# A change to a kernel

A Trainium2 kernel in Tile. Each change is traced through the code before it is run; then its result is given, and at the end why.

## The inputs

The reference program's inputs, by name, type and shape:

~~~text
x: float32 [16, 1024, 64]
adj: float32 [16, 1024, 1024]
nodemask: bool [16, 1024]
L0_gnn_t: float32 []
L0_gnn_W1: float32 [128, 64]
L0_gnn_b1: float32 [64]
L0_gnn_W2: float32 [64, 64]
L0_gnn_b2: float32 [64]
L0_gnn_E1: float32 [128, 64]
L0_gnn_be1: float32 [64]
L0_gnn_E2: float32 [64, 1]
L0_gnn_be2: float32 [1]
L1_gnn_W1: float32 [64, 128]
L1_gnn_b1: float32 [128]
L1_gnn_W2: float32 [128, 64]
L1_gnn_b2: float32 [64]
~~~

## The kernel

This version passes the check below. Parts that the changes do not touch are left out, as marked.

~~~python
import functools
from contextlib import ExitStack
import numpy as np
import concourse.bass as bass
import concourse.tile as tile
from concourse import mybir
from concourse.ap import dram_disjoint_views
from concourse._compat import with_exitstack
F32 = mybir.dt.float32
F16 = mybir.dt.float16
BF16 = mybir.dt.bfloat16
I32 = mybir.dt.int32
# ... lines 13 to 19 left out
P = 128
N = 1024
NT = N // P
C = 64
H1 = 128
Q = 32
S = 32
CG = 4
WB = 11
NW = 3
HALF = 512
EPS = 1e-5
TAU_WEIGHTS = (0.25, 0.5, 0.25)
_CONSTS = {}
# ... lines 34 to 41 left out
def constants():
    p = np.arange(P)[:, None]
    m = np.arange(P)[None, :]
    same = p // Q == m // Q
# ... lines 46 to 61 left out
    sel = np.broadcast_to(N * (k == t) + 1.0 * (k == NT + t), (P, NT, P))
    put("sel", sel.reshape(P, NT * P))
    return out
OVERHEAD = 145.0
def merge_exchange(n):
    layers = []
    top = 1 << max(0, (n - 1).bit_length() - 1)
# ... lines 69 to 77 left out
    live, out = set(need), []
    for layer in reversed(layers):
        kept = [(a, b, a in live, b in live) for a, b in layer if a in live or b in live]
        for a, b, _, _ in kept:
# ... lines 82 to 86 left out
def grids(indices):
    left, out = set(indices), []
    while left:
# ... lines 90 to 110 left out
        _, n1, s1, m2, s2 = best
# ... lines 112 to 123 left out
    for kind in (("max", "min") if policy == 2 else ("min", "max")):
# ... lines 125 to 129 left out
    at = list(at)
# ... lines 131 to 143 left out
def network(n, inner):
# ... lines 145 to 149 left out
        for cost, at, ops in beam:
# ... lines 151 to 156 left out
    _, at, ops = min(beam, key=lambda v: v[0] + OVERHEAD * len(stretches(v[1], need)))
    return ops, stretches(at, need), len(need)
G = 4
ROWS = N + 1
W = C + 2
NX = N // 2 + W
BIG = 1e30
CAPS = {1: 14, 2: 10, 3: 8, 4: 7, 5: 6, 6: 5, 7: 3}
CLASSES = ((0, 8, 156, 16), (8, 8, 60, 16), (16, 16, 40, 8), (32, 32, 28, 4), (64, 64, 20, 2))
LIMITS = ((0, 156), (8, 60), (16, 40), (32, 28), (64, 20)) + tuple(
# ... lines 167 to 172 stand in the diff
class Board:
    def __init__(self):
        self.free = dict.fromkeys("VATGS", 0.0)
        self.written, self.read = {}, {}
        self.mark = 0.0
        self.moved = 0.0
        self.table = None
class Engine:
    def __init__(self, engine, key, board):
        self.engine, self.key, self.board = engine, key, board
# ... lines 183 to 250 left out
class Job:
    def __init__(self, gen, bias):
        self.gen, self.bias = gen, bias
        self.engine, self.gate, self.ready, self.over = "V", None, 0.0, False
def run_jobs(board, jobs):
    while not all(j.over for j in jobs):
# ... lines 257 to 265 left out
        before, board.mark = j.ready, 0.0
# ... lines 267 to 271 left out
        j.ready = board.mark
        engine, more = said if isinstance(said, tuple) else (said, None)
        if more is None and (engine or "V") != j.engine:
            j.ready += HOP
        j.engine = engine or "V"
# ... lines 277 to 282 left out
        for i in jobs:
            if i.gate and i.gate():
                i.gate = None
                i.ready = max(board.mark, before, i.ready)
def sparse(ctx, tc, x, adj, nodemask, w1a, b1a, w2a, b2a, w1b, b1b, w2b, b2b, consts, out,
           flag):
    nc = tc.nc
    B = x.shape[0]
    board = Board()
    V, A, T, GP, SY = (Engine(e, k, board) for e, k in zip(
        (nc.vector, nc.scalar, nc.tensor, nc.gpsimd, nc.sync), "VATGS"))
# ... lines 294 to 299 stand in the diff
        return psum.tile([P, N], F32, tag="bank2", name=name, bufs=1)
    ident = cp.tile([P, P], F32, name="s_ident")
    SY.dma_start(ident, consts[:, slice(*_CONSTS["ident"])])
# ... lines 303 to 323 stand in the diff
    def repeated(t, n):
        return t.unsqueeze(1).to_broadcast([C, n, C])
    four = cp.tile([4, 4], F16, name="s_four")
    V.tensor_copy(four, ident[:4, :4])
    half_ident = cp.tile([P, P], F32, name="s_half_ident")
# ... lines 329 to 339 stand in the diff
    SY.dma_start(w1b_sb, w1b)
    b1b_sb = cp.tile([H1, 1], F32, name="s_b1b")
    SY.dma_start(b1b_sb, b1b.rearrange("(c o) -> c o", o=1))
    w2b_sb = cp.tile([H1, C], F32, name="s_w2b")
# ... lines 344 to 350 stand in the diff
        V.tensor_copy(sel.rearrange("k t p -> k (t p)"), sel_f)
        off_diag = pool.tile([P, P], F16, name="off_diag")
        V.tensor_scalar(off_diag, ident, -1.0, 1.0, op0=ALU.mult, op1=ALU.add)
        V.tensor_tensor(desc[:, N - P:N], desc[:, N - P:N], off_diag, op=ALU.mult)
        mask_u8 = pool.tile([P, P], U8, name="mask_u8")
        SY.dma_start(mask_u8, nodemask.rearrange("b (t p) -> (b t) p", p=P))
# ... lines 357 to 360 left out
        V.memset(info, 0.0)
        V.tensor_copy(info[:, :, :, 1], pm[:, :P].rearrange("p (b t) -> p b t", t=NT))
        for t in range(NT):
            V.memset(info[:, :, t, 3], float(t * P))
        for b in range(B):
# ... lines 366 to 373 stand in the diff
    SY.dma_start(table.rearrange("(b n) w -> b n w", n=ROWS)[:, N, :], none)
    for b in range(G, B):
        A.dma_start(table[b * ROWS:b * ROWS + N, :].rearrange("(t p) w -> p t w", p=P), rows)
    tables = dram_disjoint_views(table, B // G)
    early = [dram.tile([ROWS, W], F32, name=f"early{b}") for b in range(G)]
    for t in early:
        SY.dma_start(t[N:ROWS, :], none[0:1, :])
    hub_scores = [dram.tile([B * n, NX], F32, name=f"hub_scores{c}")
                  for c, (_, n, _, _) in enumerate(CLASSES)]
    hub_infos = [dram.tile([B * n, HI], F32, name=f"hub_infos{c}")
                 for c, (_, n, _, _) in enumerate(CLASSES)]
    score_rows = [dram.tile([N, NX], F32, name=f"score_rows{b}") for b in range(B)]
    own_rows = [dram.tile([N, W], F32, name=f"own_rows{b}") for b in range(B)]
    writes = B * (NT - 1) + sum(B * n // P for _, n, _, _ in CLASSES)
    outs = iter(dram_disjoint_views(out, writes))
    def layernorm(pool, src, dst):
        K = src.shape[1]
        mean = pool.tile([P, K], F32, tag="ln_mean", name="ln_mean")
        V.tensor_reduce(mean, src, axis=AX.X, op=ALU.add)
        V.tensor_scalar(mean, mean, 1.0 / C, None, op0=ALU.mult)
        V.tensor_tensor(src, src, mean.unsqueeze(2).to_broadcast([P, K, C]), op=ALU.subtract)
# ... lines 395 to 398 left out
        V.tensor_reduce(var, dst, axis=AX.X, op=ALU.add)
# ... lines 400 to 404 left out
        y = pool.tile([P, K], F32, tag="ln_y", name="ln_y")
        V.reciprocal(y, e)
        V.tensor_tensor(e, y, y, op=ALU.mult)
        V.tensor_tensor(e, e, var, op=ALU.mult)
# ... lines 409 to 417 stand in the diff
                yield "S", lambda b=b: done["pre"] > b - 3
            inputs[b] = pool.tile([P, NT, C], F32, tag="x_sb", name="x_sb", bufs=3)
            if b:
                SY.dma_start(inputs[b], x[b].rearrange("(t p) c -> p t c", p=P))
            for t in range(NT):
                i = b * NT + t
                if i > 5:
                    yield "S", lambda i=i: min(done["score"], done["turn"] // 2 * 2) > i - 6
                tiles[i] = pool.tile([P, N], F32, tag="a_sb", name="a_sb", bufs=6)
# ... lines 427 to 430 left out
    def score_tiles(pool):
        for b in range(B):
            for t in range(NT):
                i = b * NT + t
                yield "V", lambda i=i: i in tiles and min(done["sign"], done["store"]) > i - 4
                yield "V", tiles[i]
                score = scores[i] = pool.tile([P, N], F16, tag="score", name="score", bufs=4)
                V.scalar_tensor_tensor(score, tiles[i], 0.0,
                                       desc[:, N - P - t * P:2 * N - P - t * P],
                                       op0=ALU.is_gt, op1=ALU.mult)
                done["score"] += 1
    def sign_tiles(pool):
        for i in range(B * NT):
            b, t = divmod(i, NT)
            yield "A", lambda i=i: done["score"] > i
            junk = pool.tile([P, N], BF16, tag="junk", name="junk")
            A.activation(junk, scores[i], AF.Sign, accum_out=counts[:, b, t:t + 1])
            done["sign"] += 1
    def store_tiles():
        for i in range(B * NT):
            b, t = divmod(i, NT)
            yield "S", lambda i=i: done["score"] > i
            SY.dma_start(score_rows[b][t * P:(t + 1) * P, :N // 2], scores[i].bitcast(F32))
            done["store"] += 1
    def turn_tiles(pool):
        for i in range(B * NT):
            first, hh = i // 2 * 2, i % 2
            yield "T", lambda i=i, first=first: first + 1 in tiles and done["message"] > i - 4
            yield "T", tiles[first + 1]
            aT = turned[i] = pool.tile([P, NT // 2, 2, P], F32, tag="aT", name="aT", bufs=4)
            pts = []
            for n in range(2):
                pt = bank("pt", "pt", 2)
                for kk in range(NT // 2):
                    jt = hh * (NT // 2) + kk
                    T.transpose(pt[:, kk * P:(kk + 1) * P],
                                tiles[first + n][:, jt * P:(jt + 1) * P], ident)
                pts.append(pt)
            yield "A"
            for n in range(2):
                A.copy(aT[:, :, n, :], pts[n].rearrange("p (a b) -> p a b", b=P))
            done["turn"] += 1
            yield "T", 0
    def message_tiles(pool):
        for b in range(B):
            for h in range(2):
                pn = bank("pn", "pn", 2)
                for k in range(NT // 2):
                    i = b * NT + h * (NT // 2) + k
                    yield "T", lambda i=i: done["turn"] > i
                    if k % 2 == 0:
                        for n in range(2):
                            T.transpose(pn[:C, (k + n) * P:(k + n + 1) * P],
                                        inputs[b][:, h * (NT // 2) + k + n, :], ident)
                    cols = slice(k // 2 * 2 * P, (k // 2 + 1) * 2 * P)
                    for kk in range(NT // 2):
                        jt = k % 2 * (NT // 2) + kk
                        T.matmul(pn[C:, cols], inputs[b][:, jt, :],
                                 turned[i][:, kk].rearrange("p n q -> p (n q)"),
                                 start=(jt == 0), stop=(jt == NT - 1))
                    done["message"] += 1
                if h == 0:
                    yield "A", lambda b=b: done["mlp"] >= b
                    nodes[b] = pool.tile([P, N], F32, tag="node", name="node")
                else:
                    yield "A"
                A.copy(nodes[b][:, h * HALF:(h + 1) * HALF], pn)
                nodes[b, h] = True
    def layer0(pool):
        for b in range(B):
            yield "T", lambda b=b: done["message"] >= (b + 1) * NT and (b, 1) in nodes
            node = nodes[b]
            pre = pool.tile([P, NT, C], F32, tag="pre", name="pre")
# ... lines 504 to 530 left out
            SY.dma_start(tables[b // G][b * ROWS:b * ROWS + N, :]
                         .rearrange("(t p) w -> p t w", p=P), rows)
            done["rows"] += 1
    def places(pool):
        for b in range(B):
            gi = b // G
            if b % G == 0:
                if gi > 3:
# ... lines 539 to 546 stand in the diff
            nkey = pool.tile([P, NT], F32, tag="nkey", name="nkey", bufs=2)
            V.scalar_tensor_tensor(nkey, m, -float(N), rev, op0=ALU.mult, op1=ALU.subtract)
            V.tensor_copy(info[:, b, :, 2], m)
            yield "A"
            krow = pool.tile([2 * NT, P], F16, tag="krow", name="krow", bufs=2)
# ... lines 552 to 557 left out
            place = pool.tile([P, NT], F32, tag="place", name="place", bufs=2)
# ... lines 559 to 574 left out
            turn4 = pool.tile([4, N], F16, tag="turn4", name="turn4")
# ... lines 576 to 579 left out
                T.matmul(pi[:, s * 4:s * 4 + 4], turn4[:, s * P:(s + 1) * P], four, start=True,
                         stop=True)
            yield "A"
# ... lines 583 to 629 stand in the diff
        V.scalar_tensor_tensor(gate, inf[:, 0:2, 2], 10.0, inf[:, 0:2, 1],
                               op0=ALU.is_gt, op1=ALU.mult)
        half = pool.tile([P, 2], I32, tag="half", name="half")
        V.tensor_scalar(half, inf[:, 0:2, 2], 1.0, None, op0=ALU.add)
        V.tensor_scalar(half, half, 1, None, op0=ALU.arith_shift_right)
        step = pool.tile([P, 2], F32, tag="step", name="step")
        V.tensor_tensor(step, half, gate, op=ALU.mult)
        at = pool.tile([P, 2, 2], F32, tag="at", name="at")
# ... lines 638 to 641 left out
        nb = pool.tile([P, N], F16, tag="nb", name="nb")
        V.tensor_scalar(nb, hub, 0.0, None, op0=ALU.is_gt)
        cnt = pool.tile([P, N], F16, tag="cnt", name="cnt")
        V.tensor_tensor_scan(cnt, nb, nb, 0.0, op0=ALU.add, op1=ALU.max)
        yield
# ... lines 647 to 654 stand in the diff
                                   op0=ALU.is_equal, op1=ALU.mult,
                                   accum_out=gone[:, 1, k:k + 1])
        for k in range(2):
            V.scalar_tensor_tensor(first, first, gone[:, 1, k:k + 1], first,
                                   op0=ALU.not_equal, op1=ALU.mult)
        removes = pool.tile([P, 2, 2], F32, tag="removes", name="removes", bufs=2)
        V.scalar_tensor_tensor(removes, gone, -1.0, top[:, 0:2].unsqueeze(2).to_broadcast([P, 2, 2]),
                               op0=ALU.mult, op1=ALU.add)
        places = [(mine, b * ROWS)] + ([(early[b], 0)] if b < G else [])
        at_row = pool.tile([P, 2, 2], I32, tag="at_row", name="at_row", bufs=2)
# ... lines 665 to 673 stand in the diff
                    out=where.rearrange("n (q k) -> (n q) k", k=2),
                    out_offset=bass.IndirectOffsetOnAxis(ap=at_row[:, n, s:s + 1], axis=0),
                    in_=removes[:, s, :], in_offset=None)
        yield
        has = pool.tile([P, 2, 2], F32, tag="has", name="has")
        V.tensor_scalar(has, gone, 0.0, None, op0=ALU.is_gt)
        own = grp.tile([P, 2], F32, tag=f"own{g}", name="own")
        V.tensor_tensor(own, has[:, :, 0], has[:, :, 1], op=ALU.add)
        hinf = pool.tile([P, HI], F32, tag="hinf", name="hinf", bufs=2)
        V.memset(hinf[:, 7:8], float(b * ROWS))
        V.memset(hinf[:, 8:], float(b * N))
        V.tensor_copy(hinf[:, 0:3], inf[:, 0, 0:3])
        V.tensor_copy(hinf[:, 3:4], own[:, 0:1])
        V.tensor_copy(hinf[:, 4:6], gone[:, 0, :])
# ... lines 688 to 701 stand in the diff
        full = [P, D, K, 2]
        hit = pool.tile(full, F32, tag="hit", name="hit")
        V.tensor_tensor(hit, X[:, :, :, C:], u["ids"].unsqueeze(1).unsqueeze(3).to_broadcast(full),
                        op=ALU.is_equal)
        fill = pool.tile([P, D, K], F32, tag="fill", name="fill")
        V.tensor_tensor(fill, hit[:, :, :, 0], hit[:, :, :, 1], op=ALU.add)
        V.tensor_scalar(fill, fill, BIG, None, op0=ALU.mult)
        last = pool.tile([P, K], F32, tag="last", name="last")
# ... lines 710 to 726 left out
        for d in range(1, D):
            for k in range(K):
                A.activation(X[:, d, k, :C], X[:, d, k, :C], AF.Identity, bias=fill[:, d, k:k + 1])
# ... lines 730 to 733 left out
        A.activation(near3, near3, AF.Relu, bias=1.0, scale=-1.0)
        u["sortable"] = True
        yield "V"
# ... lines 737 to 748 stand in the diff
            if n1 > 1:
                dims.append([s1 * inner, n1])
            if n2 > 1:
                dims.append([s2 * inner, n2])
            return bass.AP(tensor=t.tensor, offset=t.offset + a0 * inner,
                           ap=dims + [[1, inner]])
        for kind, sa, sb, d, so, (a0, n1, s1, n2, s2) in network(D, inner)[0]:
            to = a0 if kind == "min" else a0 + d
            V.tensor_tensor(wires(so, to, n1, s1, n2, s2), wires(sa, a0, n1, s1, n2, s2),
                            wires(sb, a0 + d, n1, s1, n2, s2),
                            op=ALU.min if kind == "min" else ALU.max)
            yield "V", 0
# ... lines 761 to 766 left out
    def finish(pool, u, tag, n):
        bufs, xs, wt = u["bufs"], u["xs"], u["wt"]
        _, D, K, _ = bufs[0].shape
        _, runs, need = network(D, K * W)
        yield from take(tag, "A")
        ps = bank("pa", tag, n)
        sums = ps[:, :K * C].rearrange("p (k c) -> p k c", c=C)
        wires = [bufs[i][:, d, :, :C] for d0, d1, i in runs for d in range(d0, d1)]
        T.matmul(sums, ident, xs, start=True, stop=False)
# ... lines 776 to 785 left out
        held[tag] = False
# ... lines 787 to 793 left out
        held[tag] = False
# ... lines 795 to 800 left out
        held[tag] = False
        yield from take(tag, "T")
        py = bank("py", tag, n)
        py3 = py[:, :K * C].rearrange("p (k c) -> p k c", c=C)
        T.matmul(py3, ones, repeated(b2b_sb, K), start=True, stop=False)
# ... lines 806 to 809 left out
        pre = pool.tile([P, K, C], F32, tag="pre1", name="pre1")
        V.tensor_tensor(pre, py3, u["mask"].unsqueeze(2).to_broadcast([P, K, C]), op=ALU.mult)
        held[tag] = False
        V.tensor_tensor(pre, pre, xs, op=ALU.add)
# ... lines 814 to 816 left out
        for k in range(K):
            GP.indirect_dma_start(
                out=next(outs).rearrange("b n c -> (b n) c"),
                out_offset=bass.IndirectOffsetOnAxis(ap=u["out_index"][k], axis=0),
                in_=y[:, k, :], in_offset=None)
    def hub_lists(pool, c, tiles, tag="hub_sc"):
        _, n, cap, graphs = CLASSES[c]
        K = len(tiles)
# ... lines 825 to 831 stand in the diff
            sc = pool.tile([P, N], F16, tag=tag, name="hub_sc", bufs=1)
            SY.dma_start(sc.bitcast(F32), hub_scores[c][rows, :N // 2])
            SY.dma_start(hinf[:, k, :], hub_infos[c][rows, :])
            yield "V", sc
            ls = pool.tile([P, rounds * 8], F16, tag="hub_list", name="hub_list")
            for r in range(rounds):
                V.max(ls[:, r * 8:r * 8 + 8], sc)
                if r < rounds - 1:
                    V.match_replace(sc, ls[:, r * 8:r * 8 + 8], sc, 0.0)
                yield
            for q in range(2):
                V.scalar_tensor_tensor(ls, ls, hinf[:, k, 4 + q:5 + q], ls,
                                       op0=ALU.not_equal, op1=ALU.mult)
            lw = pool.tile([P, rounds * 8], F32, tag="hub_lw", name="hub_lw")
            V.tensor_scalar(lw, ls, -1.0, hinf[:, k, 6:7], op0=ALU.mult, op1=ALU.add)
            V.tensor_scalar(index[:, k], lw, float(N), hinf[:, k, 7:8], op0=ALU.min,
                            op1=ALU.add)
            V.tensor_tensor(out_index[:, k:k + 1], hinf[:, k, 0:1], hinf[:, k, 8:9], op=ALU.add)
        return dict(ids=hinf[:, :, 0], degree=hinf[:, :, 2], index=[index[:, k] for k in range(K)],
# ... lines 851 to 866 stand in the diff
            for d in range(1, D):
                GP.indirect_dma_start(out=X[:, d, k, :], out_offset=None, in_=src[k],
                                      in_offset=bass.IndirectOffsetOnAxis(
                                          ap=u["index"][k][:, d - 1:d], axis=0))
                n += 1
                if n % 3 == 0:
                    yield "G", 0
    def check_limits(pool):
        n = len(LIMITS)
        m = counts[:, :, :NT]
        many = pool.tile([P, n, B, NT], F32, tag="X0", name="many")
        for k, (_, most) in enumerate(LIMITS):
            V.tensor_scalar(many[:, k], m, float(most), None, op0=ALU.is_gt)
        sums = pool.tile([P, n, B], F32, name="sums")
        V.tensor_reduce(sums, many, axis=AX.X, op=ALU.add)
        total = bank("total", "pn", 2)
        full = pool.tile([P, P], F32, name="full")
        V.memset(full, 1.0)
        T.matmul(total[:, :n * B], full, sums.rearrange("p k b -> p (k b)"), start=True, stop=True)
        for k, (slots, _) in enumerate(LIMITS):
            V.tensor_scalar(sums[:, k, :], total[:, k * B:(k + 1) * B], float(slots), None,
                            op0=ALU.is_gt)
# ... lines 889 to 895 stand in the diff
    for gi in range(groups):
        for gs in ((0, 1), (2, 3)) if gi == 0 else ((0, 1, 2, 3),):
            for s in range(1, NT):
                parts = (gs[:2], gs[2:]) if s == 1 and len(gs) > 2 else (gs,)
                plan += [(gi, None, (s, part)) for part in parts]
                if gi == groups - 1 and s == 2:
                    plan += [(groups, 2, [tl]) for tl in range(B // CLASSES[2][3])]
        for c in (4, 3):
            per = G // CLASSES[c][3]
            plan.append((gi, c, [gi * per + k for k in range(per)]))
# ... lines 906 to 915 stand in the diff
        for n, i in enumerate(hubs):
            gi, c, what = plan[i]
            yield "S", lambda gi=gi: done["lists"] >= min((gi + 1) * G, B)
            if n > 1:
                yield "S", lambda n=n: done["fetch"] > hubs[n - 2]
            if n > 3:
                yield "S", lambda n=n: done["unit"] > hubs[n - 4]
            units[i] = yield from hub_lists(pool, c, what)
# ... lines 924 to 930 stand in the diff
            if i >= XBUFS:
                yield "G", lambda i=i: done["free"] > i - XBUFS
# ... lines 933 to 939 stand in the diff
            yield "V", lambda i=i: done["fetch"] > i
            if i > 3:
                yield "V", lambda i=i: done["unit"] > i - 4
            yield "V", units[i]["X"]
            yield from prepare(pool, units[i])
            done["prepare"] += 1
    def sorts(pool):
        for i in range(len(plan)):
            yield "V", lambda i=i: "sortable" in units.get(i, ())
# ... lines 949 to 955 stand in the diff
            yield "A", lambda i=i: min(done["sort"], done["prepare"]) > i
            def released():
                done["free"] += 1
# ... lines 959 to 1011 stand in the diff
    ctx: ExitStack,
    tc: tile.TileContext,
    x: bass.AP,
    adj: bass.AP,
    nodemask: bass.AP,
    w1a: bass.AP,
    b1a: bass.AP,
    w2a: bass.AP,
# ... lines 1020 to 1026 left out
):
    nc = tc.nc
    B = x.shape[0]
    V, A, T = nc.vector, nc.scalar, nc.tensor
    cp = ctx.enter_context(tc.tile_pool(name="cp", bufs=1))
    psum = ctx.enter_context(tc.tile_pool(name="psum", bufs=6, space=PSUM))
    psum_agg = ctx.enter_context(tc.tile_pool(name="psum_agg", bufs=1, space=PSUM))
    dram = ctx.enter_context(tc.tile_pool(name="dram", bufs=2, space=DRAM))
# ... lines 1035 to 1039 left out
    cf = cp.tile([P, _CONSTS["ids"][0]], F32, name="cf")
    nc.sync.dma_start(cf, consts[:, :_CONSTS["ids"][0]])
    def const(name, dtype):
        src = cf[:, slice(*_CONSTS[name])]
# ... lines 1044 to 1065 left out
    nc.gpsimd.iota(order, pattern=[[1, N]], base=0, channel_multiplier=0,
                   allow_small_or_imprecise_dtypes=True)
# ... lines 1068 to 1072 left out
    w1a_sb = cp.tile([C, 2, C], F32, name="w1a_sb")
    nc.sync.dma_start(w1a_sb, w1a.rearrange("(k c) h -> c k h", k=2))
    b1a_sb = cp.tile([C, 1], F32, name="b1a_sb")
    nc.sync.dma_start(b1a_sb, b1a.rearrange("(c o) -> c o", o=1))
    w2a_sb = cp.tile([C, C], F32, name="w2a_sb")
# ... lines 1078 to 1087 left out
    rows = B * NT
# ... lines 1089 to 1098 left out
        V.tensor_reduce(mean, src, axis=AX.X, op=ALU.add)
        V.tensor_scalar(mean, mean, 1.0 / C, None, op0=ALU.mult)
        xm = pool.tile([P, NT, C], F32, tag="ln_xm", name="ln_xm")
        V.tensor_tensor(xm, src, mean.unsqueeze(2).to_broadcast([P, NT, C]), op=ALU.subtract)
        sq = pool.tile([P, NT, C], F32, tag="ln_sq", name="ln_sq")
        V.tensor_tensor(sq, xm, xm, op=ALU.mult)
        var = pool.tile([P, NT], F32, tag="ln_var", name="ln_var")
        V.tensor_reduce(var, sq, axis=AX.X, op=ALU.add)
# ... lines 1107 to 1112 left out
        V.tensor_tensor(e, y, y, op=ALU.mult)
        V.tensor_tensor(e, e, var, op=ALU.mult)
        V.tensor_scalar(e, e, -0.5, 1.5, op0=ALU.mult, op1=ALU.add)
        V.tensor_tensor(y, y, e, op=ALU.mult)
        V.tensor_tensor(dst, xm, y.unsqueeze(2).to_broadcast([P, NT, C]), op=ALU.mult)
    def layer0(pool, b, x1, valid):
# ... lines 1119 to 1121 left out
        pre = pool.tile([P, NT, C], F32, tag="pre", name="pre", bufs=1)
# ... lines 1123 to 1137 left out
            at = pool.tile([P, 2], F32, tag="at", name="at")
# ... lines 1139 to 1194 left out
    def sort(pool, keys, rank):
        plan = list(stages())
        swaps = pool.tile([P, len(plan), HALF], F16, tag="swaps", name="swaps")
        cur = keys
        for k, (size, flip) in enumerate(plan):
            nxt = pool.tile([P, N], F32, tag="sorting", name="sorting", bufs=2)
            lo, hi = sides(cur, size, flip)
            nlo, nhi = sides(nxt, size, flip)
            sw = swaps[:, k, :].rearrange("p (n s) -> p n s", s=size // 2)
            V.tensor_tensor(sw, lo, hi, op=ALU.is_gt)
            V.tensor_tensor(nlo, lo, hi, op=ALU.min)
            V.tensor_tensor(nhi, lo, hi, op=ALU.max)
            cur = nxt
        back = order
        for k in range(len(plan) - 1, -1, -1):
            size, flip = plan[k]
            nxt = rank if k == 0 else pool.tile([P, N], F16, tag="ranking", name="ranking", bufs=2)
            lo, hi = sides(back, size, flip)
            nlo, nhi = sides(nxt, size, flip)
            move = pool.tile([P, HALF], F16, tag="move", name="move", bufs=2)
            mv = move.rearrange("p (n s) -> p n s", s=size // 2)
            V.tensor_tensor(mv, hi, lo, op=ALU.subtract)
            V.tensor_tensor(move, move, swaps[:, k, :], op=ALU.mult)
            V.tensor_tensor(nlo, lo, mv, op=ALU.add)
            V.tensor_tensor(nhi, hi, mv, op=ALU.subtract)
            back = nxt
        return cur
# ... lines 1222 to 1259 left out
        V.tensor_tensor(part_i, ones_i, rank_i, op=ALU.logical_shift_left)
# ... lines 1261 to 1282 left out
    def group_tables(pool, gg, bucket, word, parts):
        cs = slice(gg * CG, (gg + 1) * CG)
        full = [P, NT, CG, Q]
        tabs = pool.tile([P, 1 + NW, NT, P], BF16, tag="tabs", name="tabs")
        own = pool.tile([P, NT, P], BF16, tag="own", name="own")
# ... lines 1288 to 1292 left out
        V.tensor_tensor(own4, mine, every, op=ALU.is_equal)
# ... lines 1294 to 1297 left out
        full = [P, 3, CG, S]
# ... lines 1299 to 1313 left out
    def unit_values(pool, gg, h, tab, look, low, weight, agg, first, last):
# ... lines 1315 to 1327 left out
        for u in range(2):
            got = pool.tile([P, 1 + NW, 3, HALF], F16, tag="got", name="got")
            full = [P, 1 + NW, 3, HALF]
# ... lines 1331 to 1364 left out
    for pair in range(B // 2):
# ... lines 1366 to 1371 left out
        with tc.tile_pool(name=f"front{pair}", bufs=2) as pool:
# ... lines 1373 to 1376 left out
        with tc.tile_pool(name=f"sort{pair}", bufs=1) as pool:
            ranks(pool, x1, x1T, bucket, word, parts)
        agg = psum_agg.tile([P, 2, HALF], F32, tag="agg", name="agg")
        with tc.tile_pool(name=f"select{pair}", bufs=2) as pool, \
                tc.tile_pool(name=f"places{pair}", bufs=1) as one:
            units = [(s, g, h) for s in range(2) for g in range(C // CG) for h in range(2)]
# ... lines 1383 to 1401 left out
        with tc.tile_pool(name=f"back{pair}", bufs=2) as pool:
# ... lines 1403 to 1407 left out
                pre = pool.tile([P, NT, C], F32, tag="pre", name="pre")
# ... lines 1409 to 1437 left out
def kernel(**inputs):
# ... lines 1439 to 1442 left out
    for name in _INS + ["constants"]:
        a = constants() if name == "constants" else np.ascontiguousarray(inputs[name])
        arrays[f"in_{name}_dram"] = a
        args.append(nc.dram_tensor(f"in_{name}_dram", a.shape, mybir.dt.from_np(a.dtype),
                                   kind="ExternalInput").ap())
    args.append(nc.dram_tensor("out_0_dram", inputs["x"].shape, F32, kind="ExternalOutput").ap())
# ... lines 1449 to 1452 left out
~~~

## The check

Each version is built for the chip and then run in the instruction-level simulator with its race detector on. The run must end, and the outputs must be finite and agree with the reference within bounds. A version can fail by a data race, a semaphore race, a deadlock, NaN or inf, wrong values, a read of memory that it has not written, or a refusal by the build. The simulator fills memory that was never written with NaN and refuses most reads of bytes that still belong to an earlier tile. Tile gives a tile its slot at its first write; tiles of one tag take their slots in the order in which the code first writes them, while other ready work may be reordered; a deadlock over slots is found when the kernel is built.

## Change 1, to the kernel above

~~~diff
--- before.py
+++ after.py
@@ -167,6 +167,7 @@
     (s * P, CAPS[s]) for s in CAPS)
 LW = 18
 HI = 12
+LISTS = 3
 XBUFS = 4
 HOP = 1000
 LANDS = 1500
@@ -294,6 +295,8 @@
     cp = ctx.enter_context(tc.tile_pool(name="s_cp", bufs=1))
     psum = ctx.enter_context(tc.tile_pool(name="s_psum", bufs=2, space=PSUM))
     dram = ctx.enter_context(tc.tile_pool(name="s_dram", bufs=1, space=DRAM))
+    fronts = ExitStack()
+    fpool = fronts.enter_context(tc.tile_pool(name="s_front", bufs=1))
     def bank(name, tag="end", bufs=1):
         return psum.tile([P, HALF], F32, tag=tag, name=name, bufs=bufs)
     def bank2(name):
@@ -303,21 +306,21 @@
     ids = cp.tile([P, 2, NT], F32, name="s_ids")
     SY.dma_start(ids.rearrange("p a t -> p (a t)"), consts[:, slice(*_CONSTS["ids"])])
     node_id, rev = ids[:, 0], ids[:, 1]
-    sel = cp.tile([2 * NT, NT, P], F16, name="s_sel")
-    iota = cp.tile([P, N], F16, name="s_iota")
+    sel = fpool.tile([2 * NT, NT, P], F16, name="s_sel")
+    iota = fpool.tile([P, N], F16, name="s_iota")
     GP.iota(iota, pattern=[[1, N]], base=0, channel_multiplier=0,
             allow_small_or_imprecise_dtypes=True)
     dpos = cp.tile([P, 132], F32, name="s_dpos")
     GP.iota(dpos, pattern=[[1, 132]], base=0, channel_multiplier=0,
             allow_small_or_imprecise_dtypes=True)
-    desc = cp.tile([P, 2 * N - P], F16, name="s_desc")
+    desc = fpool.tile([P, 2 * N - P], F16, name="s_desc")
     GP.iota(desc, pattern=[[-1, 2 * N - P]], base=2 * N - P, channel_multiplier=0,
             allow_small_or_imprecise_dtypes=True)
     tau = cp.tile([P, 3], F32, name="s_tau")
     for k in range(3):
         V.memset(tau[:, k:k + 1], (k + 1) / 4)
     def bias_rows(name, b):
-        t = cp.tile([C, C], F32, name=name)
+        t = (fpool if name == "s_b2a" else cp).tile([C, C], F32, name=name)
         V.memset(t, 0.0)
         SY.dma_start(t[0:1], b.rearrange("(o c) -> o c", o=1))
         return t
@@ -329,11 +332,11 @@
     V.tensor_scalar(half_ident, ident, 0.5, None, op0=ALU.mult)
     ones = cp.tile([C, P], F32, name="s_ones")
     V.memset(ones, 1.0)
-    w1a_sb = cp.tile([2 * C, C], F32, name="s_w1a")
+    w1a_sb = fpool.tile([2 * C, C], F32, name="s_w1a")
     SY.dma_start(w1a_sb, w1a)
-    b1a_sb = cp.tile([C, 1], F32, name="s_b1a")
+    b1a_sb = fpool.tile([C, 1], F32, name="s_b1a")
     SY.dma_start(b1a_sb, b1a.rearrange("(c o) -> c o", o=1))
-    w2a_sb = cp.tile([C, C], F32, name="s_w2a")
+    w2a_sb = fpool.tile([C, C], F32, name="s_w2a")
     SY.dma_start(w2a_sb, w2a)
     b2a_sb = bias_rows("s_b2a", b2a)
     w1b_sb = cp.tile([C, H1], F32, name="s_w1b")
@@ -344,7 +347,7 @@
     SY.dma_start(w2b_sb, w2b)
     b2b_sb = bias_rows("s_b2b", b2b)
     counts = cp.tile([P, B, 2 * NT], F32, name="s_counts")
-    info = cp.tile([P, B, NT, 4], F16, name="s_info")
+    info = fpool.tile([P, B, NT, 4], F16, name="s_info")
     with tc.tile_pool(name="s_init", bufs=1) as pool:
         sel_f = pool.tile([2 * NT, NT * P], F32, name="sel_f")
         SY.dma_start(sel_f, consts[0:2 * NT, slice(*_CONSTS["sel"])])
@@ -366,8 +369,8 @@
             V.tensor_copy(info[:, b, :, 0], node_id)
             V.tensor_copy(counts[:, b, NT:], rev)
     table = dram.tile([B * ROWS, W], F32, name="table")
-    rows = cp.tile([P, NT, W], F32, name="s_rows")
-    none = cp.tile([B, W], F32, name="s_none")
+    rows = fpool.tile([P, NT, W], F32, name="s_rows")
+    none = fpool.tile([B, W], F32, name="s_none")
     V.memset(none, BIG)
     V.memset(none[:, C:], float(N))
     V.memset(rows, float(N))
@@ -409,9 +412,10 @@
         V.tensor_scalar(e, e, -0.5, 1.5, op0=ALU.mult, op1=ALU.add)
         V.tensor_tensor(y, y, e, op=ALU.mult)
         V.tensor_tensor(dst, src, y.unsqueeze(2).to_broadcast([P, K, C]), op=ALU.mult)
-    done = dict.fromkeys(("score", "turn", "message", "sign", "store", "mlp", "pre", "place", "lists",
-                          "rows", "fetch", "prepare", "sort", "free", "unit"), 0)
-    tiles, inputs, turned, scores, nodes = {}, {}, {}, {}, {}
+    done = dict.fromkeys(("score", "turn", "message", "sign", "store", "mlp", "pre", "place",
+                          "hub", "lists", "listed", "listing", "rows", "fetch", "prepare", "sort",
+                          "free", "unit"), 0)
+    tiles, inputs, turned, scores, nodes, whole = {}, {}, {}, {}, {}, {}
     def loads(pool):
         for b in range(B):
             if b > 2:
@@ -539,8 +543,8 @@
                     yield "V", lambda gi=gi: done["unit"] > group_end[gi - 4]
                 infs = grp.tile([P, G, NT, 4], F32, tag="infs", name="infs")
                 out_ids = grp.tile([P, G, NT], I32, tag="out_ids", name="out_ids")
-                ready[gi] = (infs, out_ids, [])
-            yield "T", lambda b=b: done["sign"] >= (b + 1) * NT and done["lists"] > b - 3
+                ready[gi] = (infs, out_ids, [], [])
+            yield "T", lambda b=b: done["sign"] >= (b + 1) * NT and done["lists"] > b - 4
             m = counts[:, b, :NT]
             pk = bank("pk", "small")
             T.transpose(pk[:2 * NT, :P], counts[:, b, :], ident)
@@ -583,47 +587,76 @@
             inf = infs[:, b % G]
             A.copy(inf.rearrange("p s k -> p (s k)"), pi[:, :4 * NT])
             yield "V"
-            ids = nodes[b, "ids"] = pool.tile([P, NT], I32, tag="slot_ids", name="slot_ids", bufs=3)
+            ids = grp.tile([P, NT], I32, tag=f"slot_ids{b % G}", name="slot_ids")
+            ready[gi][3].append(ids)
             V.tensor_copy(ids, inf[:, :, 0])
             V.tensor_scalar(out_ids[:, b % G], inf[:, :, 0], float(b * N), None, op0=ALU.add)
             done["place"] += 1
+    def permuted(pool, b, s, tag, bufs):
+        ps = whole[b, s] = pool.tile([P, NX], F32, tag=tag, name="permuted", bufs=bufs)
+        GP.indirect_dma_start(out=ps, out_offset=None, in_=score_rows[b],
+                              in_offset=bass.IndirectOffsetOnAxis(
+                                  ap=ready[b // G][3][b % G][:, s:s + 1], axis=0))
+    def head_fetches(pool):
+        for b in range(B):
+            yield "G", lambda b=b: (min(done["place"], done["rows"]) > b
+                                    and done["store"] >= (b + 1) * NT)
+            if b > 1:
+                yield "G", lambda b=b: done["hub"] > b - 2
+            permuted(pool, b, 1, "head1", 2)
+            yield "G", lambda b=b: done["hub"] >= b
+            permuted(pool, b, 0, "head0", 1)
+            yield "G", 0
+    def list_fetches(pool):
+        for n, (b, s) in enumerate(later):
+            if s == 2:
+                yield "G", lambda b=b: (done["lists"] > b
+                                        and (b < 2 * G or done["fetch"] > group_end[b // G - 2]))
+            if n >= LISTS:
+                yield "G", lambda n=n: done["listed"] > n - LISTS
+            permuted(pool, b, s, "permuted", LISTS)
+            yield "G", 0
+    def listed(pool, b, s, into):
+        yield "S", lambda: (b, s) in whole
+        yield "S", whole[b, s]
+        SY.dma_start(own_rows[b][s * P:(s + 1) * P, :], whole[b, s][:, N // 2:])
+        yield "V", whole[b, s]
+        scores = whole[b, s][:, :N // 2].bitcast(F16)
+        V.max(into[:, :8], scores)
+        if CAPS[s] > 8:
+            V.match_replace(scores, into[:, :8], scores, 0.0)
+            V.max(into[:, 8:16], scores)
+    def listing(pool):
+        for b, s in later:
+            if s == 2:
+                lists = pool.tile([P, NT - 2, LW - 2], F16, tag="lists", name="lists", bufs=2)
+                V.memset(lists[:, :, 8:], 0.0)
+            yield from listed(pool, b, s, lists[:, s - 2])
+            done["listed"] += 1
+            if s == NT - 1:
+                made = ready[b // G][2][b % G]
+                where = pool.tile([P, NT - 2, LW - 2], F32, tag="where", name="where")
+                full = [P, NT - 2, LW - 2]
+                V.scalar_tensor_tensor(where, lists, -1.0, made["top"][:, 2:].unsqueeze(2)
+                                       .to_broadcast(full), op0=ALU.mult, op1=ALU.add)
+                index = grp.tile(full, I32, tag=f"index{b % G}", name="index")
+                V.tensor_scalar(index, where, float(N), made["base"], op0=ALU.min, op1=ALU.add)
+                for t in range(2, NT):
+                    made[t] = index[:, t - 2]
+                done["listing"] += 1
     def neighbour_lists(pool, grp, b):
         g = b % G
-        infs, out_ids, made = ready[b // G]
+        infs, out_ids, made, _ = ready[b // G]
         inf = infs[:, g]
-        fetched = {}
-        def permuted(s):
-            ps = pool.tile([P, NX], F32, tag="hub" if s == 0 else "permuted", name="permuted",
-                           bufs=1 if s == 0 else 3)
-            GP.indirect_dma_start(out=ps, out_offset=None, in_=score_rows[b],
-                                  in_offset=bass.IndirectOffsetOnAxis(
-                                      ap=nodes[b, "ids"][:, s:s + 1], axis=0))
-            fetched[s] = ps[:, :N // 2].bitcast(F16)
-            whole[s] = ps
-        whole = {}
-        for s in (1, 0, 2, 3):
-            permuted(s)
-        hub = fetched[0]
-        lists = pool.tile([P, NT - 1, LW], F16, tag="lists", name="lists", bufs=2)
-        V.memset(lists[:, :, 9:], 0.0)
-        top = pool.tile([P, NT], F32, tag="top", name="top", bufs=2)
+        top = grp.tile([P, NT], F32, tag=f"top{g}", name="top")
         V.tensor_scalar(top, inf[:, :, 3], float(N), None, op0=ALU.add)
-        def listed(s):
-            yield "S", whole[s]
-            SY.dma_start(own_rows[b][s * P:(s + 1) * P, :], whole[s][:, N // 2:])
-            yield "V", whole[s]
-            mine_l = lists[:, s - 1, :]
-            V.max(mine_l[:, 1:9], fetched[s])
-            if CAPS[s] > 8:
-                V.match_replace(fetched[s], mine_l[:, 1:9], fetched[s], 0.0)
-                V.max(mine_l[:, 9:17], fetched[s])
-            if 3 < s + 3 < NT:
-                yield "G", 0
-                permuted(s + 3)
-        yield from listed(1)
-        yield "S", whole[0]
+        list1 = pool.tile([P, LW - 2], F16, tag="list1", name="list1", bufs=2)
+        yield from listed(pool, b, 1, list1)
+        yield "S", lambda: (b, 0) in whole
+        yield "S", whole[b, 0]
+        hub = whole[b, 0][:, :N // 2].bitcast(F16)
         for c, (first, n, _, _) in enumerate(CLASSES):
-            SY.dma_start(hub_scores[c][b * n:(b + 1) * n, :], whole[0][first:first + n, :])
+            SY.dma_start(hub_scores[c][b * n:(b + 1) * n, :], whole[b, 0][first:first + n, :])
         mine = tables[b // G]
         yield
         gate = pool.tile([P, 2], F32, tag="gate", name="gate")
@@ -647,8 +680,9 @@
         for k in range(2):
             V.scalar_tensor_tensor(nb, cnt, at[:, k, 0:1], hub, op0=ALU.is_equal, op1=ALU.mult,
                                    accum_out=gone[:, 0, k:k + 1])
+        done["hub"] += 1
         yield
-        first = lists[:, 0, 1:CAPS[1] + 1]
+        first = list1[:, :CAPS[1]]
         picked = pool.tile([P, CAPS[1]], F16, tag="picked", name="picked")
         for k in range(2):
             V.scalar_tensor_tensor(picked, iota[:, 1:CAPS[1] + 1], at[:, k, 1:2], first,
@@ -665,9 +699,7 @@
         for n, (_, base) in enumerate(places):
             V.tensor_scalar(at_row[:, n], inf[:, 0:2, 0], float(W // 2),
                             float(base * (W // 2) + C // 2), op0=ALU.mult, op1=ALU.add)
-        for s in range(2, NT):
-            yield from listed(s)
-        yield "G", lambda: done["rows"] > b
+        yield "G"
         for n, (where, _) in reversed(list(enumerate(places))):
             for s in range(2):
                 GP.indirect_dma_start(
@@ -688,14 +720,12 @@
         V.tensor_copy(hinf[:, 6:7], top[:, 0:1])
         for c, (first_slot, n, _, _) in enumerate(CLASSES):
             SY.dma_start(hub_infos[c][b * n:(b + 1) * n, :], hinf[first_slot:first_slot + n, :])
-        index = grp.tile([P, NT - 1, LW - 1], I32, tag=f"index{g}", name="index")
-        where = pool.tile([P, NT - 1, LW - 1], F32, tag="where", name="where")
-        V.scalar_tensor_tensor(where, lists[:, :, 1:], -1.0,
-                               top[:, 1:].unsqueeze(2).to_broadcast([P, NT - 1, LW - 1]),
-                               op0=ALU.mult, op1=ALU.add)
+        index = grp.tile([P, LW - 2], I32, tag=f"first{g}", name="index")
+        where = pool.tile([P, LW - 2], F32, tag="where1", name="where")
+        V.tensor_scalar(where, list1, -1.0, top[:, 1:2], op0=ALU.mult, op1=ALU.add)
         base = float(places[-1][1])
         V.tensor_scalar(index, where, float(N), base, op0=ALU.min, op1=ALU.add)
-        made.append((index, own))
+        made.append({1: index, "own": own, "top": top, "base": base})
     def prepare(pool, u):
         X = u["X"]
         _, D, K, _ = X.shape
@@ -737,12 +767,11 @@
         wt = u["wt"] = pool.tile([P, K, need], F32, tag="wt", name="wt", bufs=4)
         V.tensor_tensor(wt, near[:, :, 0], near[:, :, 2], op=ALU.add)
         V.scalar_tensor_tensor(wt, wt, 0.5, near[:, :, 1], op0=ALU.mult, op1=ALU.add)
-    def sort(pool, u, tag, n):
+    def sort(u):
         X = u["X"]
         _, D, K, _ = X.shape
         inner = K * W
-        Y = pool.tile([P, D, K, W], F32, tag=tag, name="Y", bufs=n)
-        bufs = u["bufs"] = [X, Y]
+        bufs = u["bufs"] = [X, u["Y"]]
         def wires(i, a0, n1, s1, n2, s2):
             t = bufs[i]
             dims = [t.ap[0]]
@@ -825,7 +854,7 @@
         hinf = pool.tile([P, K, HI], F32, tag="uhinf", name="uhinf", bufs=4)
         out_index = pool.tile([P, K], I32, tag="hout", name="hout", bufs=4)
         rounds = -(-cap // 8)
-        index = pool.tile([P, K, rounds * 8], I32, tag="hub_ix", name="hub_ix")
+        index = pool.tile([P, K, rounds * 8], I32, tag="hub_ix" if c > 1 else f"hub_ix{c}", name="hub_ix")
         for k, tl in enumerate(tiles):
             rows = slice(tl * P, (tl + 1) * P)
             yield "S"
@@ -851,16 +880,15 @@
                     owns=[(k, hinf[:, k, 3:4]) for k in range(K)], mask=hinf[:, :, 1],
                     own_rows=[hub_scores[c][tl * P:(tl + 1) * P, N // 2:] for tl in tiles],
                     out_index=[out_index[:, k:k + 1] for k in range(K)], D=cap + 1)
-    def slot_lists(gi, s, gs, infs, out_ids, made):
+    def slot_lists(gi, s, gs, infs, out_ids, made, _):
         sl = slice(gs[0], gs[-1] + 1)
-        owns = [(k, made[g][1][:, 1:2]) for k, g in enumerate(gs)] if s == 1 else []
+        owns = [(k, made[g]["own"][:, 1:2]) for k, g in enumerate(gs)] if s == 1 else []
         return dict(ids=infs[:, sl, s, 0], degree=infs[:, sl, s, 2], owns=owns, D=CAPS[s] + 1,
-                    index=[made[g][0][:, s - 1] for g in gs],
+                    index=[made[g][s] for g in gs],
                     own_rows=[own_rows[gi * G + g][s * P:(s + 1) * P, :] for g in gs],
                     mask=infs[:, sl, s, 1], out_index=[out_ids[:, g, s:s + 1] for g in gs])
-    def fetch(pool, u, src, tag, bufs):
-        D, K = u["D"], len(u["index"])
-        u["X"] = X = pool.tile([P, D, K, W], F32, tag=tag, name="X", bufs=bufs)
+    def fetch_rows(u, src):
+        X, D, K = u["X"], u["D"], len(u["index"])
         n = 0
         for k in range(K):
             SY.dma_start(X[:, 0, k, :], u["own_rows"][k])
@@ -889,7 +917,7 @@
         worst = pool.tile([P, 1], F32, name="worst")
         V.tensor_reduce(worst, sums.rearrange("p k b -> p (k b)"), axis=AX.X, op=ALU.max)
         V.tensor_copy(flag, worst[0:1, :])
-    grp = ctx.enter_context(tc.tile_pool(name="s_grp", bufs=4))
+    grp = ctx.enter_context(tc.tile_pool(name="s_grp", bufs=4, side="right"))
     groups = B // G
     ready, held = {}, {"end": False, "pn": False}
     plan = []
@@ -906,10 +934,11 @@
     hubs = [i for i, p in enumerate(plan) if p[1] is not None]
     units = {}
     group_end = [max(i for i, p in enumerate(plan) if p[0] == gi) for gi in range(groups)]
+    later = [(b, s) for b in range(B) for s in range(2, NT)]
     late = {}
     def front_outs(pool):
         for b in range(B):
-            yield "G", lambda b=b: min(done["place"], done["rows"]) > b and done["store"] >= (b + 1) * NT
+            yield "V", lambda b=b: done["place"] > b
             yield from neighbour_lists(pool, grp, b)
             done["lists"] += 1
     def hub_units(pool):
@@ -924,7 +953,8 @@
     def fetches(pool):
         for i, (gi, c, what) in enumerate(plan):
             if c is None:
-                yield "G", lambda last=gi * G + what[1][-1]: done["lists"] > last
+                kind, last = "lists" if what[0] == 1 else "listing", gi * G + what[1][-1]
+                yield "G", lambda kind=kind, last=last: done[kind] > last
                 units[i] = slot_lists(gi, *what, *ready[gi])
             else:
                 yield "G", lambda i=i: i in units
@@ -933,7 +963,9 @@
             src = [tables[gi] if gi < groups else table] * G
             if c is None and gi == 0:
                 src = [early[g] for g in what[1]]
-            yield from fetch(pool, units[i], src, "X", XBUFS)
+            u = units[i]
+            u["X"] = pool.tile([P, u["D"], len(u["index"]), W], F32, tag="X", name="X", bufs=XBUFS)
+            yield from fetch_rows(u, src)
             done["fetch"] += 1
     def preparations(pool):
         for i in range(len(plan)):
@@ -949,7 +981,8 @@
             if i > 1:
                 yield "V", lambda i=i: done["free"] > i - 2
             yield "V", units[i]["X"]
-            yield from sort(pool, units[i], "Y", 2)
+            units[i]["Y"] = pool.tile(list(units[i]["X"].shape), F32, tag="Y", name="Y", bufs=2)
+            yield from sort(units[i])
             done["sort"] += 1
     def ends(pool):
         for i in range(len(plan)):
@@ -959,53 +992,68 @@
             units[i]["released"] = released
             yield from finish(pool, units[i], "end", 1)
             done["unit"] += 1
-    def great_hubs(body):
+    def great_fetches():
         yield "S", lambda: "pool" in late
         pool = late["pool"]
         check_limits(pool)
         for c in (1, 0):
-            u = yield from hub_lists(pool, c, [0], "Y0")
-            yield "G"
-            yield from fetch(pool, u, [table], "X0", 1)
+            late[c] = yield from hub_lists(pool, c, [0], "great_sc")
+        for c in (1, 0):
+            u, D = late[c], CLASSES[c][2] + 1
+            yield "G", 0
+            if c:
+                pair = pool.tile([P, 2, D, 1, W], F32, tag="Y0", name="pair")
+                u["X"], u["Y"] = pair[:, 0], pair[:, 1]
+            else:
+                u["X"] = pool.tile([P, D, 1, W], F32, tag="X0", name="X")
+            yield from fetch_rows(u, [table])
+            late["fetched"] = c
+    def great_units():
+        for c in (1, 0):
+            yield "V", lambda c=c: late.get("fetched", 2) <= c
+            pool, u = late["pool"], late[c]
             yield "V", u["X"]
             yield from prepare(pool, u)
             yield "V", u["X"]
+            late["sorting"] = c
             if c == 0:
-                late["sorting"] = True
-            yield from sort(pool, u, "Y0", 1)
-            late.pop("sorting", None)
+                u["Y"] = pool.tile(list(u["X"].shape), F32, tag="Y0", name="Y")
+            yield from sort(u)
+            late.pop("sorting")
             u["released"] = lambda: None
             yield from finish(pool, u, "pn", 2)
     with tc.manual_schedule(engines={getattr(mybir.EngineType, e) for e in
                                      ("DVE", "Activation", "PE", "Pool", "SP")}):
         pool = ctx.enter_context(tc.tile_pool(name="s_body", bufs=2, side="right"))
-        fronts = ExitStack()
-        fpool = fronts.enter_context(tc.tile_pool(name="s_front", bufs=1))
         def all_fronts_out():
             yield from front_outs(fpool)
             yield "V", lambda: done["rows"] == B
             fronts.close()
             late["pool"] = ctx.enter_context(tc.tile_pool(name="s_hubs", bufs=1))
+        def front(engine):
+            return -300 if engine == "V" else -1500
         def great_bias(engine):
-            if engine == "G":
-                return -700
-            return 1000 if "sorting" in late else -500
+            return 1000 if late.get("sorting") == 0 else -500
         run_jobs(board, [
             Job(ends(pool), -2000),
             Job(preparations(pool), -1000),
             Job(loads(fpool), 0),
-            Job(score_tiles(fpool), -1500),
-            Job(sign_tiles(fpool), -1500),
-            Job(store_tiles(), -1500),
-            Job(places(fpool), -1500),
-            Job(turn_tiles(fpool), -1500),
-            Job(message_tiles(fpool), -1500),
-            Job(layer0(fpool), -1500),
-            Job(all_fronts_out(), -1500),
+            Job(score_tiles(fpool), front),
+            Job(sign_tiles(fpool), front),
+            Job(store_tiles(), front),
+            Job(places(fpool), front),
+            Job(turn_tiles(fpool), front),
+            Job(head_fetches(fpool), front),
+            Job(list_fetches(pool), -300),
+            Job(listing(pool), -300),
+            Job(message_tiles(fpool), front),
+            Job(layer0(fpool), front),
+            Job(all_fronts_out(), front),
             Job(hub_units(pool), -500),
             Job(fetches(pool), 0),
             Job(sorts(pool), 0),
-            Job(great_hubs(pool), great_bias),
+            Job(great_fetches(), -700),
+            Job(great_units(), great_bias),
         ])
 @with_exitstack
 def general(
~~~

### Trace

1. The diff in order.
- `LISTS = 3` is new.
- `fpool` (`s_front`) opens before the constants. `sel`, `iota`, `desc`, `s_b2a`, the layer-0 weights, `info`, `rows` and `none` move into it from `cp`.
- `done` gains `hub`, `listed` and `listing`; the `whole` dict becomes shared.
- `ready[gi]` becomes a 4-tuple, and `slot_ids{b % G}` moves to `grp`.
- New jobs `head_fetches` (tags `head1` x2, `head0` x1), `list_fetches` (`permuted` x3) and `listing` (`lists`, `where`, `index{g}`) appear.
- `neighbour_lists` keeps slots 0 and 1 only, with `list1`, `top{g}`, `first{g}`.
- `sort` and `fetch_rows` take `u["Y"]` and `u["X"]` from the caller. `hub_ix{c}` is used for c of 0 and 1.
- `grp` goes to the right side, and `great_hubs` splits into `great_fetches` and `great_units` with `Y0` holding a pair.
- The biases change.

2. Lifetime of the moved constants. Does anything read an `s_front` tile after `fronts.close()`? The close follows `yield from front_outs(fpool)` and `done["rows"] == B`. All lists imply all places, hence all signs and scores; all rows imply layer 0, hence messages and turns. Printed readers are `desc` in the set-up and `score_tiles`, `iota` in `neighbour_lists`, `none` in the set-up, and `rows` in the set-up and layer 0. `finish` uses `ones`, `ident`, `b2b_sb`, which stay in `cp`. `bias_rows` diverts only `"s_b2a"`. The elided parts of `prepare` and `finish` cannot be checked.

3. Stack order. On the left stand `s_cp`, then `s_front`, then a temporary `s_init`; `grp` and `s_body` are on the right. At the close `s_front` is therefore the top of the left side, and `s_hubs` takes its place. Tiles such as `dpos` are created in `cp` while `s_front` is open above it; previously `grp` tiles were created likewise while `s_front` was open above them.

4. Are heads overwritten before their readers are issued? b=0: `head1` and `head0` are fetched once place 0, row 0 and eight stores are done. b=1: `head1` goes to the second slot; `head0` waits `done["hub"] >= 1`. That count rises after `hub_scores` has been sent and after the last `accum_out=gone[:, 0, ...]` instruction that reads `hub`. b=2: `done["hub"] > 0`, so `listed(0, 1)` has been issued and `head1` slot 0 has its readers queued. The last b repeats this. No reader is issued after a reuse.

5. Lost wait. `yield "G", lambda: done["rows"] > b` before the row scatter becomes a bare `yield "G"`. Could removals precede the table rows? `listed(pool, b, 1, list1)` waits for `(b, 1) in whole`, set only after `min(done["place"], done["rows"]) > b`. The order is kept, and the DMA dependencies on those tiles remain tracked.

6. Widths of the first list. `list1` is `[P, 16]`; `CAPS[1]` is 14, so both maxima run and fill 0:8 and 8:16. `first` is columns 0:14 and `picked` uses 14 entries of `iota`. `where` and `index` are 16 wide; a unit with D=15 reads `index[:, 0]` to `index[:, 13]`. `top[:, 1:2]` is an fp32 per-partition scalar, legal on VectorE. No unwritten column is read.

7. The later lists. `later` starts (0,2), (0,3), ... (0,7), (1,2). Trip n=3 waits `listed > 0`, n=4 `listed > 1`, so each of three `permuted` slots has its readers issued. In `listing`, s=2 allocates `[P, 6, 16]` and zeroes columns 8:16; s=2 alone has CAPS 10 above 8, s=3 to 7 fill columns 0:8. At s=7, `top[:, 2:]` has 6 columns, matching `full`; `made[2..7]` take `index[:, 0..5]`. `ready[...][2][b % G]` exists because the s=2 fetch waited `done["lists"] > b`, and `made.append` precedes that increment.

8. Can `match_replace` race the own-row DMA? The DMA reads `whole[:, N//2:]`, words 512 to 577; the replacement writes fp16 columns of words 0 to 511. They are disjoint, and Tile tracks both.

9. Do the four `grp` slots recycle too soon? With B = 16 and G = 4 the groups are 0 to 3, so `if gi > 3` in `places` is never true; `slot_ids`, `top` and `first` have four tiles per tag for four slots. `index{g}` likewise has four tiles per tag. Thus no slot is reused, and no old reader is overtaken.

10. Can the gates form a circle? Fetches for s of 2 to 7 need `listing`; `listing` needs `list_fetches`; those need `lists` of the same b and, from b=8, fetches two groups earlier. `lists` needs only heads, places, rows and stores, and with four groups the look-back of `places` by four groups never applies. `places` needs `lists > b - 4`, satisfied by earlier b. Every edge goes backwards.

11. Tuple arity. `infs, out_ids, made, _ = ready[...]` and `slot_lists(gi, s, gs, infs, out_ids, made, _)` both accept the fourth element; `ready[gi][3]` gets one `ids` per b. `own` is the tile under `made[g]["own"]`.

12. Great hubs. Both lists are made first: `hub_ix1` and `hub_ix0` are separate, `uhinf` and `hout` have four slots, and `great_sc` is reused after its maxima are issued. For c=1, `pair` has 2 x 61 x 66 x 4 = 32208 bytes; for c=0, X0 and Y0 each need 157 x 66 x 4 = 41448. Does the c=0 fetch overwrite data in use? It writes X0, whose previous holder is `many`, reduced in `check_limits`. `Y0` is retaken only in the c=0 sort, after c=1's `finish` was issued.

13. Does `wires` address a half of `pair` rightly? It builds from `t.tensor`, `t.offset + a0 * inner` and `t.ap[0]`; `pair[:, 1]` carries its 61 x 66 element offset and the same partition step, so dim 0 remains one row, as the Trainium skill's SBUF page requires. `late["fetched"]` goes 2 (default), 1, 0, and `<= c` opens each unit after its own fetch.

14. Space. During the fronts the head and list tags gain two 2312-byte tiles and small `grp` tags; `index`, counted with the new `first`, shrinks from 476 to 448 bytes per slot. In the hub phase `permuted` adds 6936 and `great_sc` 2048, while `sel`, `iota`, `desc`, `rows` and others, over 10 KiB, leave. The whole sum needs elided tiles; both growths are modest.

15. Weighing. No printed line gives a fault. The riskiest access is the Pool write into single-buffered `head0`, closed by `yield "G", lambda b=b: done["hub"] >= b`; next is `pair` against Y, closed by the sequence in `great_units`. What remains is unseen space and unseen readers of moved constants. The forecast is a pass.

Verdict before the run: it passes the check (chance of passing: 77 in 100).

### Result

The version passed the check. It also gave the right result on a Trainium2 chip.

## Why change 1 passed

A near version deadlocked:

~~~text
DeadlockException: Deadlock detected!
Tile hub_sc_10083 (needed by I-10084, InstDMACopy from kernel.py::250) is waiting for a slot of tag 'hub_sc' (without tag= or offset=, a tile's tag is its name) of pool 's_body' (bufs=1); all of that tag's slots are held by hub_sc_9845.
Tile hub_ix_9805 (needed by I-10046, InstTensorScalarPtr from kernel.py::250) is waiting for a slot of tag 'hub_ix' (without tag= or offset=, a tile's tag is its name) of pool 's_hubs' (bufs=1); all of that tag's slots are held by hub_ix_9663.
If the tiles on a line above must be live at the same time, raise bufs= for their tag or give some of them another tag.
  line 1496, in kernel: with tile.TileContext(nc) as tc:
~~~

From that version to this one (the hunks that bear on the fault; 3 others are left out):

~~~diff
--- before.py
+++ after.py
@@ -854,5 +855,5 @@
         out_index = pool.tile([P, K], I32, tag="hout", name="hout", bufs=4)
         rounds = -(-cap // 8)
-        index = pool.tile([P, K, rounds * 8], I32, tag="hub_ix", name="hub_ix")
+        index = pool.tile([P, K, rounds * 8], I32, tag="hub_ix" if c > 1 else f"hub_ix{c}", name="hub_ix")
         for k, tl in enumerate(tiles):
             rows = slice(tl * P, (tl + 1) * P)
~~~

The version holds because `great_fetches` now writes both index lists before either is gathered, and `tag="hub_ix" if c > 1 else f"hub_ix{c}"` gives each its own slot in `s_hubs`, opened with `bufs=1`.

The near version used `tag="hub_ix"` for both. That is the only hunk printed; the three left out are not said to bear on the fault. Its message says that `hub_ix_9805`, needed by I-10046, an `InstTensorScalarPtr`, waits for `hub_ix_9663`. These are likely the c=0 and c=1 lists. The first is read by the indirect DMAs of `fetch_rows(u, [table])`, which come after the second list in the code, and its slot stays held until they are done.

A further part of the loop is likely this: the stalled VectorE write holds up the readers of `hub_sc_9845`. The `hub_sc_10083` load then blocks the sync queue; what holds the Pool gathers that read the first list is not in the message.

The old `great_hubs` ran list, fetch and sort for c=1 before listing c=0, so one slot sufficed there. The message gives the held slot; that a slot stays held until its tile's readers are done is Tile's release rule, which the message does not state. The near version had no program for a chip; this one also passed on a chip.

The trace in hindsight. Step 12 decided it: "`hub_ix1` and `hub_ix0` are separate" is the closure that the near version lacked; the four slots for `hout` it already had. Its sizes recount: 61 x 66 x 4 x 2 = 32208 and 157 x 66 x 4 = 41448. Step 10 tested only the gates between jobs, and the near deadlock was over slots; step 15 ranked `head0` first and did not name the index slot. Step 14 leaves out the second index tag (at most 256 bytes more) and the `lists` and `where` tiles that stay in `s_body`; neither sum was complete. Steps 2 and 14 rested partly on left-out lines; the pass settles the doubt about space, and of late readers it shows only that none did harm.

To carry over. When a generator that listed and fetched one unit at a time is split so that several lists are written before the first fetch, count the slots of every tag whose tile is read by the later fetch.
